# A change to a kernel

A Trainium2 kernel in raw Bass. Each change is traced through the code before it is run; then its result is given, and at the end why.

## The inputs

From the reference program:

~~~python
kernel_name = 'mk_vit_tower_d1_tok_img512_r4_bef040'
~~~

The reference program's inputs, by name, type and shape:

~~~text
x: float32 [128, 3, 224, 224]
L0_tok_W: float32 [128, 2352]
L0_tok_b: float32 [128]
L0_tok_class_token: float32 [1, 128]
L0_tok_pos_embed: float32 [65, 128]
L0_attn_W_ih: float32 [512, 128]
L0_attn_W_hh: float32 [512, 128]
L0_attn_b_ih: float32 [512]
L0_attn_b_hh: float32 [512]
L0_ffn_router_w: float32 [16, 128]
L0_ffn_router_b: float32 [16]
L0_ffn_w1: float32 [16, 512, 128]
L0_ffn_b1: float32 [16, 512]
L0_ffn_w2: float32 [16, 128, 512]
L0_ffn_b2: float32 [16, 128]
~~~

## The kernel

This version passes the check below. Parts that the changes do not touch are left out, as marked.

~~~python
from contextlib import ExitStack
import numpy as np
import concourse.bass as bass
from concourse import mybir
P = 128
B, C, IMG, GRID, HID = 128, 3, 224, 8, 128
PATCH = IMG // GRID
IN_D = C * PATCH * PATCH
T = GRID * GRID + 1
KC = IN_D // P
KREST = IN_D - KC * P
KBIAS = 64
KS = 8
E, FF = 16, 512
FC = FF // P
TOKENS = T * B
HALVES = 2
ROWS = HALVES * P
CAP = TOKENS + ROWS
TILES_B = (2 * TOKENS - E) // ROWS + E
ROW = HID + 2
EPS = 1e-5
W_SCALE = 1024.0
G_SCALE = 256.0
E_SCALE = 256.0
PIECE = 256
PIECES = E * 2 * FF // PIECE
TWICE = 16
NE = 7
UG = 8
SIZES = [8] * 6 + [6, 4, 4, 3]
EARLY_GROUPS = 6
THIN = 4
THREE = 3
EARLY = 32
SINGLE_IN, SINGLE_DOWN = 16, 5
AHEAD = 64
assert EARLY <= -(-(2 * P * sum(SIZES[:EARLY_GROUPS]) - E * (ROWS - 1)) // ROWS)
NX = 4
NPOS = 4
NP = 24
NO_ROW = float(1 << 20)
CHUNK = 6
EARLIER, BETWEEN, AHEAD_OF_END = 5, 6, 3
FIRST_SPAN, SECOND_SPAN = 32, 54
CHUNKS = [(t, min(CHUNK, T - t)) for t in range(0, BETWEEN * CHUNK, CHUNK)]
CHUNKS += [(t, min(CHUNK, T - t)) for t in range(BETWEEN * CHUNK, T, CHUNK)]
NB = 4
FIRST_IN = EARLY + E
SECOND_IN = (2 * P * SECOND_SPAN - E) // ROWS + E
BACK_AT = (52, 57, 62, 67, 71, 74)
assert EARLIER * CHUNK <= FIRST_SPAN and (BETWEEN + AHEAD_OF_END) * CHUNK <= SECOND_SPAN
assert (2 * P * FIRST_SPAN - E) // ROWS + E <= FIRST_IN
NO = 12
C_ID, C_TRI, C_ONE, C_IOTA, C_EBASE, C_TOK, C_BSC, C_POW, C_J = np.cumsum([0, P, P, P, UG * E, E, T, 4, 1]).tolist()
C_END = C_J + 1
def constants():
    c = np.zeros((P, C_END), np.float32)
    c[:, C_ID:C_TRI] = np.eye(P)
    c[:, C_TRI:C_ONE] = np.triu(np.ones((P, P)), 1)
    c[:, C_ONE:C_IOTA] = 1.0
    c[:, C_IOTA:C_EBASE] = np.tile(np.arange(E) - E, UG)
    c[:, C_EBASE:C_TOK] = np.arange(E) * CAP
    c[:, C_TOK:C_BSC] = 2 * (T * np.arange(P)[:, None] + np.arange(T))
    c[:, C_POW] = -0.5
    c[:, C_BSC:C_POW] = [0.5, 0.5, 1.0, 0.5]
    c[:, C_J] = ROWS * np.arange(P)
    return c
def tower(nc, x, w, w_rest, cls, pos, w_ih, w_hh, b_ih, b_hh, rw, rb, we, b1, b2, const, out):
    F32, F16, I32 = mybir.dt.float32, mybir.dt.float16, mybir.dt.int32
    ALU, ACT, AX = mybir.AluOpType, mybir.ActivationFunctionType, mybir.AxisListType
    ctx = ExitStack()
    with ctx:
        def sb(name, shape, dt=F32):
            return ctx.enter_context(nc.sbuf_tensor(name, shape, dt))
        def sem(name):
            return ctx.enter_context(nc.semaphore(name))
        sent = nc.dram_tensor("sent", [E * CAP + ROWS, ROW], F32, kind="Internal").ap()
        back = nc.dram_tensor("back", [2 * TOKENS, HID], F32, kind="Internal").ap()
# ... lines 80 to 86 left out
        def piece_of_field(words):
            spent[0] += words
            return field[:, spent[0] - words:spent[0]]
        def chunks_of_field():
            return piece_of_field(KS * P // 2).bitcast(F16).rearrange("p (a b) -> p a b", a=KS)
# ... lines 92 to 104 left out
        late = ex_lo[:, E // 2:E, :, :].rearrange("p e m f -> p (e m f)").bitcast(F32)
# ... lines 106 to 123 left out
        GATE_AT = (1, 0, 4, 2)
# ... lines 125 to 131 left out
        ynT = sb("ynT", [HID, 2, B])
        pay = sb("pay", [P, NP, ROW])
        lg = sb("lg", [P, T, E])
        top = sb("top", [P, 2, T])
# ... lines 136 to 147 left out
        slotf = sb("slotf", [P, 2, UG])
        slot_own = sb("slot_own", [P, 4, 2, UG], I32)
        sums = sb("sums", [P, 2, 5 * E])
        whole = sb("whole", [P, 2, E], I32)
# ... lines 152 to 154 left out
        over = sb("over", [P, 3 * E])
# ... lines 156 to 166 left out
        def part(words):
            used[0] += words
            return arena[:, used[0] - words:used[0]]
# ... lines 170 to 176 left out
        pair = [ctx.enter_context(nc.psum_tensor(f"pair{i}", [P, 1024], F32)) for i in range(4)]
# ... lines 178 to 182 left out
        def ps_hT(t):
            return ps_h[:, 0:P] if t < T - 1 else ps_T[:, 0:P]
        def ps_logits(a, b):
            return ps_logit[:, a * E:b * E]
        def alternates(j, single):
            return j >= single and j % 2 == 1
        def previous(j, single):
            return max([i for i in range(j) if alternates(i, single) == alternates(j, single)], default=None)
        def ps_in(j):
            return bank[6 if alternates(j, SINGLE_IN) else 0][:, 0:ROWS]
        def ps_down(j):
            return bank[4 if alternates(j, SINGLE_DOWN) else 1][:, 0:HALVES * HID]
        def ps_up(n, half):
            return bank[(3, 7, 2, 5)[2 * (n % 2) + half]]
        def ps_ranks(g, a, b):
            return (ps_rank[:, a * E:b * E] if ready(g) <= AHEAD else ps_logit[:, (UG + a) * E:(UG + b) * E])
        ps_plan = (ps_rank[:, (UG + 1) * E:], ps_logit[:, (UG + 1) * E:])
        first_in, weights_in = sem("first_in"), sem("weights_in")
# ... lines 201 to 216 left out
        h_ps, h1_done = sem("h_ps"), sem("h1_done")
        yn_done = sem("yn_done")
        yT_ps, yT_done = sem("yT_ps"), sem("yT_done")
        logit_ps = sem("logit_ps")
        r_logits, r_dve, r_rank = sem("r_logits"), sem("r_dve"), sem("r_rank")
        ids_done = sem("ids_done")
        sent_done = [sem(f"sent_done{i}") for i in range(NP)]
        ex_in = [sem(f"ex_in{i}") for i in range(NE)]
        ex_hi_done, ex_lo_done = sem("ex_hi_done"), sem("ex_lo_done")
# ... lines 226 to 239 left out
        add_a, add_b, scaled_second = sem("add_a"), sem("add_b"), sem("scaled_second")
        out_done = sem("out_done")
        N_FIRST, N_WEIGHTS, N_CONST = 2, 4, 3
        R_MASK, R = 12, 16
        GROUPS = len(SIZES)
        STARTS = np.cumsum([0] + SIZES).tolist()
        def slots(step, tile, steps_first=False):
            for n in range(-5, AHEAD + TILES_B + 4):
                if n <= AHEAD or steps_first:
                    step(n)
                if n >= AHEAD - 3:
                    tile(n - AHEAD)
                if n > AHEAD and not steps_first:
                    step(n)
        def tiles_planned(eng, j):
            if j == 0:
                eng.wait_ge(early_done, 2)
            if j == EARLY:
                eng.wait_ge(late_done, 2)
        def place(t):
            g = max(i for i in range(GROUPS) if STARTS[i] <= t)
            return g, t - STARTS[g]
        def quick(g):
            return SIZES[g] < UG
        def slot_of(t, usual, *late):
            return t + usual if t < T - len(late) else late[t - T + len(late)]
        def shifts(t):
            return slot_of(t, 1, AHEAD + 2)
        def transposes_y(t):
            return slot_of(t, 2, AHEAD + 2, AHEAD + 3)
        def logits_at(t):
            return slot_of(t, 2, AHEAD + 3, AHEAD + 4)
        def starting(g):
            return logits_at(STARTS[g + 1] - 1) + 1
        def pieces_at(g):
            return starting(g) + (1 if starting(g) >= AHEAD else 0)
        def slots_taken(g):
            return 2 if quick(g) else 6 if g < THIN else 4
        def ready(g):
            return pieces_at(g) + slots_taken(g)
        def routed(g):
            return ready(g) + (1 if g < THIN else 0)
        def token_at(slots, n):
            return next((t for t in range(max(n - 5, 0), min(n, T - 1) + 1) if slots(t) == n), -1)
        def send_slots():
            slots, n, room = {}, 0, 0
            for t in range(T):
                for choice in range(2):
                    first = routed(place(t)[0]) + 1
                    if first > n or room == 0:
                        n = max(first, n + 1)
                        room = 2 if n < PIECES - TWICE else 3 if n < AHEAD else 4
                    slots.setdefault(n, []).append((t, choice))
                    room -= 1
            return slots
        PLAN_A, PLAN_B = ready(EARLY_GROUPS - 1), ready(GROUPS - 1)
        assert PLAN_A + 7 <= AHEAD - 3 and PLAN_B + 8 <= AHEAD + EARLY - 3
        def pieces_of(n):
            first = 2 * n if n < TWICE else n + TWICE
            return [p for p in range(first, first + (2 if n < TWICE else 1)) if 0 <= p <= PIECES - 1]
        def through(eng, s, t):
            eng.wait_ge(s, (t + 1))
        SOFTMAX = ((0, FIRST_SPAN, ready(3) + 4), (FIRST_SPAN, SECOND_SPAN, ready(6) + 2))
        LOADS = {**{at: m for m, at in enumerate(BACK_AT)}, 76: 6, 78: 7, 80: 8}
        STORES = {at + 9: m for m, at in enumerate(BACK_AT)}
        SINGLY, TWO = ((0,), (1,), (2,), (3,), (4, 5)), ((0, 1), (2, 3), (4, 5))
        SCALED = {at + 2 + k: (m, i) for m, at in enumerate(BACK_AT) for k, i in enumerate(SINGLY if m < 3 else TWO)}
        ADDED = {at + 4 + k: (m, i) for m, at in enumerate(BACK_AT) for k, i in enumerate(TWO)}
        SUMMED = {at + 7 + k: (m, k) for m, at in enumerate(BACK_AT) for k in range(2)}
        def tiles_landed(eng, tiles):
            for q in range(NO):
                eng.wait_ge(y_out[q], 16 * HALVES * len(range(q, tiles, NO)))
        def norms(n):
            there = [k for k, t in ((0, n + 2), (1, n - 1)) if 0 <= t <= T - 1]
            return slice(there[0], there[-1] + 1) if there else None
        def normed(n):
            return (n + 3)
        def rows_of(region, row):
            return region[bass.ds(row, ROWS), :].rearrange("(p a) w -> p a w", a=HALVES)
        def rows_sent(eng, t):
            eng.wait_ge(sent_done[t % NP], (t // NP + 1) * 32)
        def patches_in(eng, t):
            eng.wait_ge(x_in[(t - 1) % NX], ((t - 1) // NX + 1) * 32)
        block = ctx.enter_context(nc.Block())
        @block.sync
        def _(sp):
            at_row, at_expert, at_pad = (sp.alloc_register(name) for name in ("at_row", "at_expert", "at_pad"))
            def load_patches(t):
                q = (t - 1) % NX
                row = (t - 1) * IN_D
                here = x[bass.ds(row, KC * P), :].rearrange("(p c) b -> p c b", c=KC)
                if t <= 2:
                    sp.dma_start(xraw[q][:, KS:KC, :], here[:, KS:KC, :]).then_inc(x_in[q], 16)
                else:
                    sp.dma_start(xraw[q][:, 0:KC, :], here).then_inc(x_in[q], 16)
                sp.dma_start(xraw[q][0:KREST, KC, :], x[bass.ds(row + KC * P, KREST), :]
                             ).then_inc(x_in[q], 16)
                if t <= 2:
                    sp.dma_start(xraw[q][:, 0:KS, :], here[:, 0:KS, :]).then_inc(x_head[q], 16)
            sp.wait_ge(ones_in, 1)
            load_patches(1)
            for dst, src in ((h0[:, 3, :], cls.partition_broadcast(P)), (cst[:, :], const)):
                sp.dma_start(dst, src).then_inc(first_in, 16)
            def step(n):
                t = n + 6
# ... lines 345 to 352 left out
                if 0 <= t <= T - 1:
                    if t >= NPOS:
                        through(sp, h0_done, t - NPOS)
                    sp.dma_start(posr[:, t % NPOS, :],
                                 pos[bass.ds(t, 1), :].rearrange("a h -> (a h)").partition_broadcast(P)
                                 ).then_inc(pos_in[t % NPOS], 16)
                if n == -4:
# ... lines 360 to 365 left out
                for piece in pieces_of(n + 2):
                    if piece >= NE:
                        through(sp, ex_lo_done, piece - NE)
                    sp.dma_start(ex_raw[:, piece % NE, :], we[:, bass.ds(piece * PIECE, PIECE)]
                                 ).then_inc(ex_in[piece % NE], 16)
                if n == 10:
                    sp.wait_ge(setup_dve, 2)
                    sp.dma_start(rows_of(sent, E * CAP), pad[:, :, :]).then_inc(pads, 16)
                e = n - PLAN_B - 4
                if 0 <= e <= E - 1:
                    if e == 0:
                        sp.wait_ge(pad_rows, 1)
                    sp.reg_load(at_pad, padi[0:1, e:e + 1])
                    row = sp.snap(at_pad, min_val=0, max_val=E * CAP - ROWS)
                    sp.dma_start(rows_of(sent, row), pad[:, :, :]).then_inc(pads, 16)
            def load_back(m):
                t, size = CHUNKS[m]
                if m >= NB:
                    through(sp, add_b, m - NB)
                sp.dma_start(bk[m % NB][:, 0:2 * size, :], back.rearrange("(b r) h -> b r h", r=2 * T)
                             [:, 2 * t:2 * (t + size), :]).then_inc(bk_in[m % NB], 16)
            def store_out(m):
                t, size = CHUNKS[m]
                through(sp, add_b, m)
                sp.dma_start(out[:, t:t + size, :], h1[:, t:t + size, :]).then_inc(out_done, 16)
            def step_b(n):
                j = n + 3
                if 0 <= j <= TILES_B - 1:
                    if j == 0:
                        sp.wait_ge(tok_done, (T - 1 - 3))
                        sp.wait_ge(lo_done, (T - 1 - 3))
                        for t in range(STARTS[EARLY_GROUPS] - NP, STARTS[EARLY_GROUPS]):
                            rows_sent(sp, t)
                    if j == EARLY:
                        for t in range(T - NP, T):
                            rows_sent(sp, t)
                        sp.wait_ge(pads, 16 * (E + 1))
# ... lines 403 to 406 left out
                    sp.reg_load(at_row, tabi[0:1, 1, j:j + 1])
                    row = sp.snap(at_row, min_val=0, max_val=E * CAP)
                    sp.dma_start(xt[j % 4], rows_of(sent, row)).then_inc(xt_in[j % 4], 16)
                j = n + 1
                if 0 <= j <= TILES_B - 1:
# ... lines 412 to 418 left out
                    sp.dma_start(b2r[:, j % 4, :],
                                 b2[bass.ds(e, 1), :].rearrange("a h -> (a h)").partition_broadcast(P)
                                 ).then_inc(b2_in[j % 4], 16)
                if n in STORES:
# ... lines 423 to 432 left out
            tiles_landed(sp, TILES_B)
            for m in range(BETWEEN + AHEAD_OF_END, len(CHUNKS)):
                load_back(m)
            for m in range(BETWEEN, len(CHUNKS)):
                store_out(m)
            sp.wait_ge(out_done, 16 * len(CHUNKS))
        @block.scalar
        def _(act):
# ... lines 441 to 452 left out
            def split(t, a, b):
                q, r = (t - 1) % NX, (t - 1) % 2
                return act.activation(xhi[r][:, a:b, :], xraw[q][:, a:b, :], ACT.Copy)
            def recurrent_weights():
                act.wait_ge(first_in, 16 * N_FIRST)
                act.wait_ge(weights_in, 16 * N_WEIGHTS)
                act.activation(wih_hi[:, :, :], wih, ACT.Copy, scale=G_SCALE)
                act.activation(whh_hi[:, :, :], whh, ACT.Copy, scale=0.5 * G_SCALE)
                act.activation(tri16[:, :], cst[:, C_TRI:C_ONE], ACT.Copy)
                act.activation(ones16[:, :], cst[:, C_ONE:C_IOTA], ACT.Copy).then_inc(setup_act, 1)
            def step(n):
# ... lines 464 to 473 left out
                if t >= 0:
                    through(act, yT_ps, t)
                    if t >= 2:
                        through(act, logit_ps, t - 2)
# ... lines 478 to 497 left out
                if t >= 0:
# ... lines 499 to 501 left out
                    act.activation(pay[:, t % NP, 0:HID], h1[:, t, :], ACT.Identity, bias=shift2[:, t % 2:t % 2 + 1],
                                   scale=rstd[:, 1:2]).then_inc(yn_done, 1)
                t = n + 2
                if 0 <= t <= T - 1:
# ... lines 506 to 509 left out
                for p in pieces_of(n):
                    act.wait_ge(ex_in[p % NE], (p // NE + 1) * 16)
                    flat_hi = ex_hi[:, :, :, :].rearrange("p e m f -> p (e m f)")
                    piece = ex_raw[:, p % NE, :]
                    act.activation(flat_hi[:, bass.ds(p * PIECE, PIECE)], piece, ACT.Copy, scale=E_SCALE)
                    act.activation(piece, piece, ACT.Copy, scale=E_SCALE).then_inc(ex_hi_done, 1)
                for k, (t0, t1, at) in enumerate(SOFTMAX):
                    if n == at + 1:
                        exponents(k, t0, t1)
            def exponents(k, t0, t1):
                act.wait_ge(under, 2 * (k + 1))
                act.activation(lg[:, t0:t1, :], lg[:, t0:t1, :], ACT.Exp)
                act.activation(top[:, 1, t0:t1], top[:, 1, t0:t1], ACT.Exp).then_inc(exp_done, 1)
            def scale_second(m, which):
                t, size = CHUNKS[m]
                act.wait_ge(bk_in[m % NB], 16 * (m // NB + 1))
                for i in which:
                    last = act.activation(bk[m % NB][:, 2 * i + 1, :], bk[m % NB][:, 2 * i + 1, :], ACT.Identity,
                                          scale=gates[:, 1, t + i:t + i + 1])
                if which[-1] == size - 1:
                    last.then_inc(scaled_second, 1)
            def gelu(n, half, e):
                act.wait_ge(up_ps, 2 * n + half + 1)
                up = ps_up(n, half)
                for i in range(2):
                    cols = slice(i * ROWS, (i + 1) * ROWS)
                    last = act.activation(up[:, cols], up[:, cols], ACT.Gelu,
                                          bias=b1s[:, bass.ds(e * FC + 2 * half + i, 1)], scale=1.0 / E_SCALE)
                last.then_inc(gelu_done, 1)
            def round_off(n):
                act.wait_ge(gelu_done, 2 * n + 2)
                if n >= 4:
                    through(act, down_ps, n - 4)
                act.activation(hhi[n % 4], pair[n % 2][:, :], ACT.Copy).then_inc(hhi_done, 1)
            def step_b(n):
                if 0 <= n <= TILES_B - 1:
                    tiles_planned(act, n)
                    act.reg_load(expert_of, tabi[0:1, 0, n:n + 1])
                    e = act.snap(expert_of, min_val=0, max_val=E - 1)
                    gelu(n, 0, e)
                    gelu(n, 1, e)
                    round_off(n)
                if n in SCALED:
                    if SCALED[n] == (0, (0,)):
                        act.wait_ge(gate_done, 3)
                    scale_second(*SCALED[n])
            slots(step, step_b)
            for m in range(BETWEEN, BETWEEN + AHEAD_OF_END):
                scale_second(m, range(CHUNKS[m][1]))
            exponents(2, SECOND_SPAN, T)
            act.wait_ge(gate_done, 6)
            for m in range(BETWEEN + AHEAD_OF_END, len(CHUNKS)):
                scale_second(m, range(CHUNKS[m][1]))
        @block.vector
        def _(dve):
# ... lines 565 to 577 left out
            def constants_in():
                dve.memset(sums[:, :, :], 0.0)
                dve.memset(clipped[:, :], 0.0)
                dve.memset(bases[:, 2 * E:], float(E * CAP)).then_inc(tabs_clear, 1)
                dve.wait_ge(first_in, 16 * N_FIRST)
                dve.wait_ge(weights_in, 16 * N_WEIGHTS)
# ... lines 584 to 598 left out
            def step(n):
                t = n + 1
                if 0 <= t <= T - 1:
                    through(dve, xT_hi_done, t)
                    dve.tensor_tensor(xT_lo[:, t % 2, :], ps_T[:, 0:P], xT_hi[:, t % 2, :],
                                      ALU.subtract).then_inc(xT_lo_done, 1)
                for g in range(GROUPS):
                    if starting(g) == n:
                        route_logits(g, STARTS[g], SIZES[g])
                t0, t1 = n + 2, n - 1
                pre, post = 0 <= t0 <= T - 1, 0 <= t1 <= T - 1
# ... lines 610 to 637 left out
                if both:
                    ins.then_inc(moments, 1)
                    dve.wait_ge(moments, normed(n))
                    dve.tensor_scalar(veps[:, both], mv[:, both, 1], EPS, None, ALU.add).then_inc(veps_done, 1)
                if 0 <= n <= T - 1:
                    through(dve, gates_done, n)
# ... lines 644 to 646 left out
                    dve.scalar_tensor_tensor(c2, cab[:, 0, :], 0.5, cab[:, 1, :], ALU.mult, ALU.add).then_inc(c_done, 1)
                    routing(n)
                def shift_of(t):
                    dve.wait_ge(rstd_done, normed(t + 1))
                    dve.scalar_tensor_tensor(shift2[:, t % 2:t % 2 + 1], mv[:, 1, 0:1], -1.0, rstd[:, 1:2], ALU.mult,
                                             ALU.mult).then_inc(shift_done, 1)
                if pre and post:
                    shift_of(t1)
                if pre:
                    dve.wait_ge(rstd_done, normed(n))
                    if t0 >= 2:
                        through(dve, xT_ps, t0 - 2)
                    dve.tensor_scalar(xn[:, t0 % 2, :], src0, mv[:, 0, 0:1], rstd[:, 0:1], ALU.subtract,
                                      ALU.mult).then_inc(xn_done, 1)
                if 0 <= n <= T - 1:
                    through(dve, tc_done, n)
                    dve.scalar_tensor_tensor(h2_hi[:, n % 2, :], gate[:, 2, :], 1.0, tc[:, :], ALU.add,
                                             ALU.mult).then_inc(h_hi_done, 1)
                    dve.scalar_tensor_tensor(h2[:, n % 2, :], gate[:, 2, :], 1.0, tc[:, :], ALU.add,
                                             ALU.mult).then_inc(h_done, 1)
                    through(dve, h_hi_done, n)
                    through(dve, h_done, n)
                    dve.tensor_tensor(h2_lo[:, n % 2, :], h2[:, n % 2, :], h2_hi[:, n % 2, :],
                                      ALU.subtract).then_inc(h_lo_done, 1)
                    rest_of_choice(n)
                t = token_at(shifts, n)
                if t + 2 > T - 2:
                    shift_of(t)
                t = n + 4
                if 1 <= t <= T - 1:
                    q, r = (t - 1) % NX, (t - 1) % 2
                    dve.wait_ge(hi_done, t)
                    dve.tensor_tensor(xlo[r][:, :, :], xraw[q][:, 0:KS, :], xhi[r][:, :, :],
                                      ALU.subtract).then_inc(lo_done, 1)
                if n == -2:
                    constants_in()
                if n > T - 1:
                    routing(n)
                    rest_of_choice(n)
                if n == PLAN_B:
                    dve.wait_ge(r_dve, R * GROUPS)
                    dve.tensor_copy(padi[:, :], count[0:1, :]).then_inc(pad_rows, 1)
                for span, g in enumerate((3, 6)):
                    if n == ready(g) + 1:
                        dve.wait_ge(r_dve, g * R + R_MASK + 2)
                        whole_tiles(plan_a, span)
                for late in (False, True):
                    k = n - (PLAN_B if late else PLAN_A)
                    if 0 <= k <= (6 if late else 8):
                        plan_piece(k, late)
                for k, (t0, t1, at) in enumerate(SOFTMAX):
                    if n == at:
                        below_most(t0, t1)
            class Group:
                def __init__(self, g, t0, m, count):
                    self.g, self.m, self.count = g, m, count
                    self.L = lg[:, t0:t0 + m, :]
                    self.D, self.K, self.L2, self.iota = (
                        a[:, 0:m, :] for a in (below, cand, rest, cst[:, C_IOTA:C_EBASE].rearrange(
                            "p (t e) -> p t e", e=E)))
                    self.OH = [oh[:, k, 0:m, :] for k in range(2)]
                    self.most = [top[:, k, t0:t0 + m] for k in range(2)]
                    self.which = (tag[:, t0:t0 + m, 1], second[:, 0:m])
                def by(self, ins):
                    ins.then_inc(r_dve, 1)
                    self.count += 1
                def seen(self):
                    dve.wait_ge(r_dve, self.g * R + self.count)
                def wide(self, row):
                    return row.unsqueeze(2).to_broadcast([P, self.m, E])
                def find(self, k, q):
                    def most():
                        self.by(dve.tensor_reduce(self.most[k], q, AX.X, ALU.max))
                    def less():
                        self.by(dve.tensor_tensor(self.D, q, self.wide(self.most[k]), ALU.subtract))
                    def candidates():
                        self.by(dve.scalar_tensor_tensor(lines(self.K), lines(self.D), 0.0, lines(self.iota),
                                                         ALU.is_ge, ALU.mult))
                    def first():
                        self.by(dve.tensor_reduce(self.which[k], self.K, AX.X, ALU.min))
                    def mask():
                        self.by(dve.tensor_tensor(self.OH[k], self.iota, self.wide(self.which[k]), ALU.is_equal))
                    return most, less, candidates, first, mask
                def without_first(self):
                    self.by(dve.scalar_tensor_tensor(lines(self.L2), lines(self.OH[0]), -1e30, lines(self.L),
                                                     ALU.mult, ALU.add))
                def both(self):
                    self.by(dve.tensor_tensor(mask16[:, 0:self.m, :], self.OH[0], self.OH[1], ALU.add))
                def choose(self, a, b):
                    steps = (*self.find(0, self.L), self.without_first, *self.find(1, self.L2), self.both)
                    assert len(steps) == R_MASK
                    for step in steps[a:b]:
                        if self.g >= 1 or self.count >= 1:
                            self.seen()
                        step()
            def lines(a):
                return a.rearrange("p t e -> p (t e)")
            def route_logits(g, t0, m):
                dve.wait_ge(logit_ps, (t0 + m))
                if g == 0:
                    dve.wait_ge(const_in, 16 * N_CONST)
                dve.tensor_tensor(lg[:, t0:t0 + m, :], ps_logits(0, m).rearrange("p (t e) -> p t e", e=E),
                                  rbs[:, 0:m, :], ALU.add).then_inc(r_logits, 1)
            def route_choice(g, t0, m, a, b):
                through(dve, r_logits, g)
                Group(g, t0, m, a).choose(a, b)
            def route_ranks(g, t0, m):
                r = Group(g, t0, m, R_MASK)
                dve.wait_ge(r_rank, (g + 1))
                r.by(dve.tensor_tensor(rank[:, 0:m, :], ps_ranks(g, 0, m).rearrange("p (t e) -> p t e", e=E),
                                       count[:, :].unsqueeze(1).to_broadcast([P, m, E]), ALU.add))
                r.seen()
                r.by(dve.tensor_tensor(count[:, :], count[:, :], ps_ranks(g, m, m + 1), ALU.add))
            def route_slots(g, t0, m):
                r = Group(g, t0, m, R_MASK + 2)
                r.seen()
                r.by(dve.tensor_tensor(own[:, :, 0:m, :], rank[:, 0:m, :].unsqueeze(1).to_broadcast([P, 2, m, E]),
                                       oh[:, :, 0:m, :], ALU.mult))
                r.seen()
                if g >= 1:
                    dve.wait_ge(ids_done, g)
                r.by(dve.tensor_reduce(slotf[:, :, 0:m], own[:, :, 0:m, :], AX.X, ALU.add))
                assert r.count == R
            def rest_of_choice(n):
                for g in range(GROUPS):
                    k, steps = n - pieces_at(g), R_MASK // slots_taken(g)
                    if 0 <= k < slots_taken(g) and steps > THREE:
                        route_choice(g, STARTS[g], SIZES[g], k * steps + THREE, (k + 1) * steps)
            def routing(n):
                for g in range(GROUPS):
                    if ready(g) == n:
                        route_ranks(g, STARTS[g], SIZES[g])
                    if routed(g) == n:
                        route_slots(g, STARTS[g], SIZES[g])
                for g in range(GROUPS):
                    k, steps = n - pieces_at(g), R_MASK // slots_taken(g)
                    if 0 <= k < slots_taken(g):
                        route_choice(g, STARTS[g], SIZES[g], k * steps, k * steps + min(steps, THREE))
            done = {False: 0, True: 0}
            LEFT = 2 * E
            ENDS = (1, 0)
            SHIFT = ROWS.bit_length() - 1
            expert, offset, first_row, second_half, third_half = (tab1[:, k:k + 1] for k in range(5))
            def by(late, ins):
                ins.then_inc(plan_b if late else plan_a, 1)
                done[late] += 1
            def seen(late):
                dve.wait_ge(plan_b if late else plan_a, done[late])
            def tiles_of(row, late, more, less):
                by(late, dve.scalar_tensor_tensor(whole[:, 0, :], count[:, :], float(more), less, ALU.add,
                                                  ALU.subtract))
                seen(late)
                by(late, dve.tensor_scalar(whole[:, 1, :], whole[:, 0, :], SHIFT, SHIFT, ALU.logical_shift_right,
                                           ALU.logical_shift_left))
                seen(late)
                by(late, dve.tensor_copy(row, whole[:, 1, :]))
                seen(late)
            def whole_tiles(s, span):
                tiles_of(ceiled[:, span, :], False, ROWS - 1, cst[:, C_EBASE:C_TOK])
            def plan_piece(k, late):
                m = TILES_B - EARLY if late else EARLY
# ... lines 808 to 814 left out
                def prefix(rounds):
                    for i in rounds:
                        there, here = sums[:, i % 2], sums[:, (i + 1) % 2]
                        by(late, dve.tensor_tensor(here[:, LEFT:LEFT + entries], there[:, LEFT:LEFT + entries],
                                                   there[:, LEFT - 2 ** i:LEFT + entries - 2 ** i], ALU.add))
                        seen(late)
                if k == 0:
                    if late:
                        tiles_of(lengths[:, 2 * E:], late, ROWS - 1, base[2])
                    else:
                        dve.wait_ge(r_dve, R * EARLY_GROUPS)
                        dve.wait_ge(tabs_clear, 1)
                        tiles_of(taken[:, 0:E], late, 0, cst[:, C_EBASE:C_TOK])
# ... lines 828 to 841 left out
                if k == 3:
                    prefix(range(3, 6 if late else 5))
                    by(late, dve.tensor_scalar(over[:, 0:entries], ends, start, None, ALU.is_le))
                    seen(late)
                if k == 4:
# ... lines 847 to 856 left out
                if k == 5:
                    if late:
                        dve.wait_ge(plan_read, 1)
                    for a, column in enumerate((expert, first_row)):
                        dve.tensor_scalar(diagonals[:, a, 0:m], cst[:, C_ID:C_ID + m], column, None,
                                          ALU.mult).then_inc(plan_diagonals, 1)
                if k == 6:
# ... lines 864 to 867 left out
                    dve.wait_ge(plan_read, 1 + late)
                    by(late, dve.tensor_scalar(tabi[:, 0, j0:j0 + m], tabj[0:1, 0, j0:j0 + m], float(E - 1), None,
                                               ALU.min))
                    dve.tensor_scalar(tabi[:, 1, j0:j0 + m], tabj[0:1, 1, j0:j0 + m], float(E * CAP), None,
                                      ALU.min).then_inc(late_done if late else early_done, 1)
                    seen(late)
                    dve.tensor_scalar(tabj[:, 0, j0:j0 + m], tabj[:, 0, j0:j0 + m], float(E - 1), -float(E), ALU.min,
                                      ALU.add).then_inc(late_done if late else early_done, 1)
                if k == 7:
                    by(late, dve.tensor_scalar(clipped[:, 1:], ends, float(EARLY * ROWS), None, ALU.min))
                    seen(late)
                    by(late, dve.tensor_tensor(taken[:, :], clipped[:, 1:], clipped[:, 0:2 * E], ALU.subtract))
# ... lines 880 to 891 left out
            def remainder(n):
                through(dve, hhi_done, n)
                dve.tensor_tensor(hlo[n % 4], pair[n % 2][:, :], hhi[n % 4], ALU.subtract).then_inc(hlo_done, 1)
            def step_b(n):
# ... lines 896 to 926 left out
                if n == TILES_B // 2:
                    below_most(SECOND_SPAN, T)
                if 0 <= n - TILES_B // 2 - 2 <= 2:
                    gates_of(0, n - TILES_B // 2 - 2, 0, SECOND_SPAN)
                if n in ADDED:
                    if ADDED[n][1][0] == 0:
# ... lines 933 to 937 left out
            def below_most(t0, t1):
                dve.tensor_tensor(lg[:, t0:t1, :], lg[:, t0:t1, :],
                                  top[:, 0, t0:t1].unsqueeze(2).to_broadcast([P, t1 - t0, E]),
                                  ALU.subtract).then_inc(under, 1)
                dve.tensor_tensor(top[:, 1, t0:t1], top[:, 1, t0:t1], top[:, 0, t0:t1], ALU.subtract
                                  ).then_inc(under, 1)
            def gates_of(span, k, t0, t1):
                if k == 0:
                    dve.wait_ge(exp_done, 2 + span)
                    dve.tensor_reduce(total[:, t0:t1], lg[:, t0:t1, :], AX.X, ALU.add).then_inc(gate_done, 1)
                if k == 1:
                    dve.wait_ge(gate_done, 3 * span + 1)
                    dve.reciprocal(gates[:, 0, t0:t1], total[:, t0:t1]).then_inc(gate_done, 1)
                if k == 2:
                    dve.wait_ge(gate_done, 3 * span + 2)
                    dve.tensor_tensor(gates[:, 1, t0:t1], top[:, 1, t0:t1], gates[:, 0, t0:t1], ALU.mult
                                      ).then_inc(gate_done, 1)
            def add_first(m, which):
                t, size = CHUNKS[m]
                dve.wait_ge(bk_in[m % NB], 16 * (m // NB + 1))
                for i in which:
                    ins = dve.scalar_tensor_tensor(h1[:, t + i, :], bk[m % NB][:, 2 * i, :],
                                                   gates[:, 0, t + i:t + i + 1], h1[:, t + i, :], ALU.mult, ALU.add)
                if which[-1] == size - 1:
                    ins.then_inc(add_a, 1)
            def add_second(m, a, b):
                t, size = CHUNKS[m]
                through(dve, add_a, m)
                through(dve, scaled_second, m)
                here = h1[:, t + a:t + b, :]
                ins = dve.tensor_tensor(here, here, bk[m % NB].rearrange("p (i k) h -> p i k h", k=2)[:, a:b, 1, :],
                                        ALU.add)
                if b == size:
                    ins.then_inc(add_b, 1)
            slots(step, step_b)
            for m in range(BETWEEN, len(CHUNKS)):
                if m == BETWEEN + AHEAD_OF_END:
                    for k in range(3):
                        gates_of(1, k, SECOND_SPAN, T)
                    dve.wait_ge(gate_done, 6)
                add_first(m, range(CHUNKS[m][1]))
                add_second(m, 0, CHUNKS[m][1])
        @block.gpsimd
        def _(pool):
            sends = send_slots()
            def step(n):
                for piece in pieces_of(n - 1):
                    through(pool, ex_hi_done, piece)
                    flat_hi = ex_hi[:, :, :, :].rearrange("p e m f -> p (e m f)")
                    flat_lo = ex_lo[:, :, :, :].rearrange("p e m f -> p (e m f)")
                    here = bass.ds(piece * PIECE, PIECE)
                    pool.tensor_tensor(flat_lo[:, here], ex_raw[:, piece % NE, :], flat_hi[:, here],
                                       ALU.subtract).then_inc(ex_lo_done, 1)
                both = norms(n)
                if both and n <= AHEAD:
                    power(n, both)
                for g in range(GROUPS):
                    if routed(g) + 1 == n:
                        pool.wait_ge(r_dve, (g + 1) * R)
                        if g >= 4:
                            for k in range(STARTS[g - 4], STARTS[g - 3]):
                                rows_sent(pool, k)
                        m, a = SIZES[g], STARTS[g] % NP
                        pool.tensor_copy(slot_own[:, g % 4, :, 0:m], slotf[:, :, 0:m]).then_inc(ids_done, 1)
                        for k in range(STARTS[g], STARTS[g + 1]):
                            if k >= NP:
                                rows_sent(pool, k - NP)
                        pool.tensor_copy(pay[:, a:a + m, HID:ROW], tag[:, STARTS[g]:STARTS[g + 1], :]
                                         ).then_inc(tagged, 1)
                for i, (t, choice) in enumerate(sends.get(n, ())):
                    if both and n > AHEAD and i == 1:
                        power(n, both)
                    g, col = place(t)
                    if choice == 0:
                        pool.wait_ge(ids_done, (g + 1))
                        through(pool, tagged, g)
                        through(pool, yn_done, t)
                    pool.indirect_dma_start(
                        sent, bass.IndirectOffsetOnAxis(ap=slot_own[:, g % 4, choice, col:col + 1], axis=0),
                        pay[:, t % NP, :], None, bounds_check=E * CAP - 1, oob_is_err=False
                    ).then_inc(sent_done[t % NP], 16)
                if both and n > AHEAD and len(sends.get(n, ())) < 2:
                    power(n, both)
            def power(n, both):
                pool.wait_ge(veps_done, normed(n))
                if n - 1 >= 1:
                    through(pool, yn_done, n - 2)
                pool.tensor_tensor(rstd[:, both], veps[:, both],
                                   cst[:, C_POW:C_POW + 1].to_broadcast([P, both.stop - both.start]),
                                   ALU.pow).then_inc(rstd_done, 1)
            def step_b(n):
                j = n - 3
                if 0 <= j <= TILES_B - 1:
                    through(pool, dst_done, j)
                    through(pool, y_done, j)
                    for k in range(HALVES):
                        pool.indirect_dma_start(back, bass.IndirectOffsetOnAxis(ap=dsti[j % NO][:, k:k + 1], axis=0),
                                                yo[j % NO][:, k, :], None, bounds_check=2 * TOKENS - 1,
                                                oob_is_err=False).then_inc(y_out[j % NO], 16)
            slots(step, step_b, steps_first=True)
        @block.tensor
        def _(pe):
            pe.wait_ge(setup_act, 1)
            ident = cst[:, C_ID:C_TRI]
            def project(t, a, b):
                bank_of, q, r = ps_tok[t % 2][:, 0:HID], (t - 1) % NX, (t - 1) % 2
                for c in range(a, b):
                    if c < KS:
                        parts = [(l[r][:, c, :], w_[:, c, :]) for l, w_ in ((xhi, whi), (xhi, wlo), (xlo, whi))]
                    else:
                        rows = slice(0, P if c < KC else KBIAS + 1)
                        parts = [(xraw[q][rows, c, :], ws[rows, c - KS, :])]
                    for k, (l, w_) in enumerate(parts):
                        last = pe.matmul(bank_of, l, w_, start=(c == KS and k == 0), stop=(c == KS - 1 and k == 2))
                return last
            def step(n):
                if 0 <= n <= T - 1:
                    if n >= 1:
                        through(pe, h_hi_done, n - 1)
                    here = ps_gate[n % 2]
                    for g in range(4):
                        for w_ in (whh_hi, whh_lo):
                            pe.matmul(here[:, g * B:(g + 1) * B], w_[:, g, :], h2_hi[:, (n - 1) % 2, :],
                                      start=False, stop=False, skip_group_check=True)
                    if n >= 1:
                        through(pe, h_lo_done, n - 1)
                    for g in range(4):
                        last = pe.matmul(here[:, g * B:(g + 1) * B], whh_hi[:, g, :], h2_lo[:, (n - 1) % 2, :],
                                         start=False, stop=True, skip_group_check=True)
                    last.then_inc(gates_ps, 1)
                t = n - 1
# ... lines 1069 to 1076 left out
                if t >= 0:
                    through(pe, yn_done, t)
                    if t == T - 2:
                        through(pe, h1_done, T - 1)
                    if 0 <= t + 3 <= T - 1:
                        through(pe, xT_lo_done, t + 3)
                    if t >= 1:
                        through(pe, yT_done, t - 1)
                    pe.transpose(ps_T[:, P:2 * P], pay[:, t % NP, 0:HID], ident).then_inc(yT_ps, 1)
                t = n + 1
                if 0 <= t <= T - 1:
# ... lines 1088 to 1093 left out
                    for g in range(4):
                        for k, (w_, r) in enumerate(((wih_hi, xT_hi), (wih_hi, xT_lo), (wih_lo, xT_hi))):
                            pe.matmul(ps_gate[t % 2][:, g * B:(g + 1) * B], w_[:, g, :], r[:, t % 2, :],
                                      start=(g == 0 and k == 0), stop=False, skip_group_check=True)
                def rank_of(g):
                    m = SIZES[g]
                    pe.wait_ge(r_dve, g * R + R_MASK)
                    if n > PLAN_A + 5 and n <= AHEAD:
                        pe.wait_ge(plan_read, 1)
                    pe.matmul(ps_ranks(g, 0, m), tri16[:, :], mask16[:, 0:m, :], start=True, stop=False,
                              skip_group_check=True)
                    for k in range(1, m + 1):
                        last = pe.matmul(ps_ranks(g, k, m + 1), ones16[:, :], mask16[:, 0:m + 1 - k, :],
                                         start=False, stop=(k == m), skip_group_check=True)
                    last.then_inc(r_rank, 1)
                for g in range(GROUPS):
                    if ready(g) == n <= AHEAD:
                        rank_of(g)
                def transpose_x():
                    t = n + 2
                    if 0 <= t <= T - 1:
                        if t == 0:
                            pe.wait_ge(first_in, 16 * N_FIRST)
                        through(pe, xn_done, t)
                        if t >= 4:
                            through(pe, yT_done, t - 4)
                        pe.transpose(ps_T[:, 0:P], xn[:, t % 2, :], ident).then_inc(xT_ps, 1)
                t = n + 3
                if 1 <= t <= T - 1:
                    for k in {1: (1, 2), 2: ()}.get(t, (t,)):
                        patches_in(pe, k)
                        if k > 2:
# ... lines 1126 to 1133 left out
                    project(t, 0, KS).then_inc(tok_done, 1)
                if n < 0 or t > T - 1:
                    transpose_x()
                t = token_at(logits_at, n)
                if t >= 0:
                    through(pe, yT_done, t)
                    g, col = place(t)
                    if t == 0:
                        pe.wait_ge(const_in, 16 * N_CONST)
                    elif col == 0:
                        through(pe, r_logits, g - 1)
                    for k in range(GROUPS):
                        if AHEAD < ready(k) < n:
                            pe.wait_ge(r_dve, k * R + R_MASK + 2)
                    pe.matmul(ps_logits(col, col + 1), ynT[:, t % 2, :], rws[:, :], start=True,
                              stop=True).then_inc(logit_ps, 1)
                for g in range(GROUPS):
                    if ready(g) == n > AHEAD:
                        rank_of(g)
                for late in (False, True):
                    if n == (PLAN_B if late else PLAN_A) + 5:
                        m = TILES_B - EARLY if late else EARLY
                        pe.wait_ge(plan_diagonals, 2 + 2 * late)
# ... lines 1157 to 1162 left out
            def step_b(n):
                j = n + 1
                if 0 <= j <= TILES_B - 1:
                    pe.wait_ge(xt_in[j % 4], (j // 4 + 1) * 16)
                    if j == 0:
                        through(pe, h0_done, T - 1)
                    if previous(j, SINGLE_IN) is not None:
                        through(pe, in_done, previous(j, SINGLE_IN))
                    elif j > 0:
# ... lines 1172 to 1175 left out
                if 0 <= n <= TILES_B - 1:
# ... lines 1177 to 1183 left out
                    for half in range(2):
# ... lines 1185 to 1188 left out
                        elif n == 0:
                            g = max(k for k in range(GROUPS) if ready(k) <= AHEAD)
                            pe.wait_ge(r_dve, g * R + R_MASK + 2)
                            pe.wait_ge(plan_read, 1)
                        else:
                            through(pe, h1_done, T - 2)
                        for i in range(2):
                            c = 2 * half + i
                            for k, (w_, r) in enumerate(((ex_hi, x_hi), (ex_hi, x_lo), (ex_lo, x_hi))):
                                w1 = w_[:, bass.ds(e, 1), 0, c * P:(c + 1) * P].rearrange("p a f -> p (a f)")
                                last = pe.matmul(ps_up(n, half)[:, i * ROWS:(i + 1) * ROWS], w1, r,
                                                 start=(k == 0), stop=(k == 2))
# ... lines 1201 to 1220 left out
def kernel(**inputs):
# ... lines 1222 to 1224 left out
    def whole(v):
        return np.ascontiguousarray(v)
# ... lines 1227 to 1249 left out
    args = {k: nc.dram_tensor(f"in_{k}", list(v.shape), mybir.dt.from_np(v.dtype), kind="ExternalInput").ap()
            for k, v in arrays.items()}
    out = nc.dram_tensor("out_tower", [B, T, HID], mybir.dt.float32, kind="ExternalOutput").ap()
# ... lines 1253 to 1256 left out
~~~

## The check

Each version is built for the chip and then run in the instruction-level simulator with its race detector on. The run must end, and the outputs must be finite and agree with the reference within bounds. A version can fail by a data race, a semaphore race, a deadlock, NaN or inf, wrong values, a read of memory that it has not written, or a refusal by the build. The simulator fills memory that was never written with NaN and refuses most reads of bytes that still belong to an earlier tile.

## Change 1, to the kernel above

~~~diff
--- before.py
+++ after.py
@@ -28,9 +28,9 @@
 TWICE = 16
 NE = 7
 UG = 8
-SIZES = [8] * 6 + [6, 4, 4, 3]
-EARLY_GROUPS = 6
-THIN = 4
+SIZES = [8] * 5 + [4, 4, 6, 4, 4, 3]
+EARLY_GROUPS = 7
+THIN = 0
 THREE = 3
 EARLY = 32
 SINGLE_IN, SINGLE_DOWN = 16, 5
@@ -292,14 +292,14 @@
                     slots.setdefault(n, []).append((t, choice))
                     room -= 1
             return slots
-        PLAN_A, PLAN_B = ready(EARLY_GROUPS - 1), ready(GROUPS - 1)
+        PLAN_A, PLAN_B = ready(EARLY_GROUPS - 1) + 2, ready(GROUPS - 1)
         assert PLAN_A + 7 <= AHEAD - 3 and PLAN_B + 8 <= AHEAD + EARLY - 3
         def pieces_of(n):
             first = 2 * n if n < TWICE else n + TWICE
             return [p for p in range(first, first + (2 if n < TWICE else 1)) if 0 <= p <= PIECES - 1]
         def through(eng, s, t):
             eng.wait_ge(s, (t + 1))
-        SOFTMAX = ((0, FIRST_SPAN, ready(3) + 4), (FIRST_SPAN, SECOND_SPAN, ready(6) + 2))
+        SOFTMAX = ((0, FIRST_SPAN, ready(3) + 4), (FIRST_SPAN, SECOND_SPAN, ready(7) + 2))
         LOADS = {**{at: m for m, at in enumerate(BACK_AT)}, 76: 6, 78: 7, 80: 8}
         STORES = {at + 9: m for m, at in enumerate(BACK_AT)}
         SINGLY, TWO = ((0,), (1,), (2,), (3,), (4, 5)), ((0, 1), (2, 3), (4, 5))
@@ -989,6 +989,10 @@
                     pool.tensor_tensor(flat_lo[:, here], ex_raw[:, piece % NE, :], flat_hi[:, here],
                                        ALU.subtract).then_inc(ex_lo_done, 1)
                 both = norms(n)
+                ahead = sends_ahead(n)
+                for t, choice in ahead:
+                    through(pool, yT_ps, n - 2)
+                    send(t, choice)
                 if both and n <= AHEAD:
                     power(n, both)
                 for g in range(GROUPS):
@@ -1004,20 +1008,26 @@
                                 rows_sent(pool, k - NP)
                         pool.tensor_copy(pay[:, a:a + m, HID:ROW], tag[:, STARTS[g]:STARTS[g + 1], :]
                                          ).then_inc(tagged, 1)
-                for i, (t, choice) in enumerate(sends.get(n, ())):
+                for i, (t, choice) in enumerate(sends.get(n, ())[len(ahead):]):
                     if both and n > AHEAD and i == 1:
                         power(n, both)
-                    g, col = place(t)
-                    if choice == 0:
-                        pool.wait_ge(ids_done, (g + 1))
-                        through(pool, tagged, g)
-                        through(pool, yn_done, t)
-                    pool.indirect_dma_start(
-                        sent, bass.IndirectOffsetOnAxis(ap=slot_own[:, g % 4, choice, col:col + 1], axis=0),
-                        pay[:, t % NP, :], None, bounds_check=E * CAP - 1, oob_is_err=False
-                    ).then_inc(sent_done[t % NP], 16)
+                    send(t, choice)
                 if both and n > AHEAD and len(sends.get(n, ())) < 2:
                     power(n, both)
+            def sends_ahead(n):
+                if n > AHEAD or len(sends.get(n, ())) < 3:
+                    return []
+                return [(t, choice) for t, choice in sends[n][:1] if routed(place(t)[0]) + 1 < n]
+            def send(t, choice):
+                g, col = place(t)
+                if choice == 0:
+                    pool.wait_ge(ids_done, (g + 1))
+                    through(pool, tagged, g)
+                    through(pool, yn_done, t)
+                pool.indirect_dma_start(
+                    sent, bass.IndirectOffsetOnAxis(ap=slot_own[:, g % 4, choice, col:col + 1], axis=0),
+                    pay[:, t % NP, :], None, bounds_check=E * CAP - 1, oob_is_err=False
+                ).then_inc(sent_done[t % NP], 16)
             def power(n, both):
                 pool.wait_ge(veps_done, normed(n))
                 if n - 1 >= 1:
~~~

### Trace

1. Diff, hunk by hunk.
 - `SIZES`, `EARLY_GROUPS`, `THIN`: 11 groups instead of 10, early groups 7, no six-slot group. This touches the schedule, `r_dve`, `ids_done`, `slot_own[g % 4]` and the `pay` tag columns.
 - `PLAN_A` gains 2.
 - `SOFTMAX` takes its second time from `ready(7)`.
 - Pool: `sends_ahead(n)` issues one send before `power`, behind `through(pool, yT_ps, n - 2)`.
 - Pool: the send body becomes `send(t, choice)`, and the remaining loop skips the sends already issued.

2. Sizes. 40+4+4+6+4+4+3 = 65 = T. STARTS = 0, 8, 16, 24, 32, 40, 44, 48, 54, 58, 62, 65. The `EARLY` assertion sums the first seven, 48 as before. Tag writes `pay[:, a:a + m]` with a = STARTS % 24 give 40→16..20, 44→20..24, 48→0..6, 54→6..10, 58→10..14, 62→14..17. None passes 24.

3. Schedule. `starting` = 10, 18, 26, 34, 42, 46, 50, 56, 60, 64, 69. `pieces_at` moves the last two to 65 and 70. `ready` = 14, 22, 30, 38, 46, 48, 52, 58, 62, 67, 72, and `routed` equals `ready`. PLAN_A = 52 + 2 = 54, as before (50 + 4). PLAN_B = 72. The assertions read 61 <= 61 and 80 <= 93.

4. Do neighbouring groups collide in `oh`, `mask16`, `rank` or `slotf`? At n = 46, group 4 does ranks and slots, and group 5 starts its choice. `routing` runs ranks and slots in its first loop and choices in its second, and `seen()` waits `r_dve` at 5*16 + 0 before group 5's first step. PE has finished with `mask16`, since `route_ranks` waits `r_rank` >= 5. `slotf` is held by `dve.wait_ge(ids_done, g)`: group 5 at slot 48 needs the Pool copy of group 4 at slot 47. Closed.

5. Sends. First slots are 15, 23, 31, 39, 47, 49, 53, 59, 63, 68, 73. Groups 0 to 3 fill 15..46 at two a slot. Group 4 takes 47 (t=32 twice), 48 (33,33,34), and so on to 52 (39,39,40). Groups 5 and 6 end at 57 with 46,47,47. Group 7 takes 59..62, group 8 63..65, group 9 68..69, group 10 73..74. Reuse of `slot_own[g % 4]`: group 8 at 63 waits rows of group 4, issued by 52; group 7 at 59 waits group 3, issued by 46. `rows_sent(k - NP)` for group 8 covers tokens 30..33, issued by 48. SP's first gather, at slot 61, waits tokens 24..47, issued by 57. No wait precedes its own producer on the queue.

6. Does the new `yT_ps` wait make a cycle with `power(n)`? Ahead sends fall at 48..57, 60, 61, 62 and 64; at 59 and 63 the first send's group has routed + 1 equal to n, so the list is empty. At n = 48 the wait is for token 46, whose transpose PE makes in step 48. That needs `yn_done` 46, which rests on `power(47)`, and `xT_lo_done` 49, which rests on `xn` of DVE step 47 and so also on `power(47)`. Nothing there needs `power(48)`. At n = 64 the wait is for token 62; PE has first passed tile 0's input at slot 63, fed by sends issued by 57. No cycle. The middle of PE's step is partly left out.

7. Does the ahead send keep its guards? `send` retains `ids_done`, `tagged` and `yn_done` for choice 0. At 53 the ahead send is (40, 1), after (40, 0) at 52 on the same queue. `routed + 1 < n` ensures that the copies ran in an earlier slot. The slice `[len(ahead):]` sends nothing twice. Closed.

8. `SOFTMAX`: the first is at 38 + 4 = 42, the second at 58 + 2 = 60, over tokens 32..53. Group 7 ends at token 53 and its choices end at slot 57, so `lg` is free. Both times equal the former ones.

9. Which other line names group 6? `for span, g in enumerate((3, 6)):` with `if n == ready(g) + 1` and `whole_tiles(plan_a, span)`. The diff leaves it. Formerly group 6 was the size-6 group, so `count` covered STARTS[7] = 54 tokens = `SECOND_SPAN`. Now group 6 ends at token 47: at slot 53 `count` covers 48 tokens, and `ceiled[:, 1, :]` rounds that up. The 54-token boundary is group 7. Span 0 with group 3 still covers 32.

10. What rests on `ceiled[:, 1]`? `lengths[:, 2 * E:]` is formed from `count + ROWS - 1` less `base[2]`, a third section of tiles after two earlier ones. `SECOND_IN = (2 * P * SECOND_SPAN - E) // ROWS + E` = 53 + 16 = 69 tiles: the number after which every row of the first 54 tokens should be out. The lines joining `ceiled` to `base`, and those in `step_b` that use `LOADS` with `SECOND_IN`, are left out; the names and the assertion `(BETWEEN + AHEAD_OF_END) * CHUNK <= SECOND_SPAN` (54 <= 54) state the contract.

11. With 48 tokens in the boundary, the first two sections hold at most 47 + 16 = 63 tiles. Rows of tokens 48..53 beyond the rounded-up part move to the third section, expert by expert, mixed with tokens 54..64. High experts' rows can then sit in tiles after 69. `load_back(8)` reads tokens 48..53 from `back` at tile step 80, before the final `tiles_landed(sp, TILES_B)`.

12. Does another wait order it? `through(sp, add_b, m - NB)` waits for chunk 4, done by DVE at tile step 79; that chain waits on no `y_out` of later tiles. Pool has then usually issued up to tile 76, so values may be right, yet issued is not landed: the Trainium skill's DMA page makes only the full completion semaphore count show landed data. With typical counts about 73 tiles hold rows, so some of tiles 69..72 carry rows of tokens 48..53 with no ordering to the read.

13. Is the total still sound? The third section only grows; per expert the tiles still end at the rounded-up count, so the tile bound of 80 holds and values stay finite when timing is kind.

14. Forecast: the send reordering and the group schedule close. The stale `(3, 6)` leaves chunk 8's read of `back` unordered against scatter writes of late tiles. A race is likelier to be reported than NaN from unwritten rows, since most writes will have landed by then. The doubt is in the unseen wait before that load.

Verdict before the run: it fails with a data race (chance of passing: 27 in 100).

### Result

The version failed with a data race.

~~~text
RaceCondition: Single-core race (core 0)
READ(back) without proper synchronization with prior op WRITE(back) that updates y_out9 to 176, but this READ only waited on y_out9 >= 160. Both are SDMA packets (numbered per (queue, engine) ring, over the whole run, in the order their producers registered them): prior is packet #268 on SWDGE queue 0 (qPoolDynamic) engine 0; current is packets on HWDGE queue of SP (qSPDynamicHW) engines 0,1,2,3,4,5,6,7,8,9,10,11,12,13,14,15 (#458 on engine 0): different DMA queues, and nothing but a waited semaphore orders packets across queues. Remedy: wait the earlier DMA's semaphore before issuing the late [cut]
Prior Instruction I-12458 :  PL DMACopy out=[dt.float32@back_set:[[128, 16640], [1, 128]]] in=[dt.float32@patches_set+3368:[[9728, 128], [1, 128]], dt.int32@patches_set+1058:[[9728, 128], [1, 1]], R[Pool_val_16639_12456]] queue=qPoolDynamic mode=Copy oob_is_err=False cce_op=AluOpType.bypass single_packet=False ant_dge_precooked=False  update:S[y_out9]+=16
Current Instruction I-2305 :  SP DMACopy wait:S[add_b]>=5 out=[dt.float32@field_set:[[6784, 128], [1, 1536]]] in=[dt.float32@back_set+12288:[[16640, 128], [1, 1536]]] queue=qSPDynamicHW mode=Copy oob_is_err=True cce_op=AluOpType.bypass single_packet=False ant_dge_precooked=True  update:S[bk_in0]+=16
~~~

## Trying a fix

Steps 9 to 12 found it. The SP read at offset 12288 is chunk 8 (2*48*128; `add_b` >= 5, `bk_in0`). Its `y_out9` >= 160 equals five tiles, the count for `SECOND_IN` = 69; the Pool write bringing 176 is tile 69's first half. Group 7 ends the 54 tokens.

~~~diff
--- before.py
+++ after.py
@@ -687,5 +687,5 @@
                     dve.wait_ge(r_dve, R * GROUPS)
                     dve.tensor_copy(padi[:, :], count[0:1, :]).then_inc(pad_rows, 1)
-                for span, g in enumerate((3, 6)):
+                for span, g in enumerate((3, 7)):
                     if n == ready(g) + 1:
                         dve.wait_ge(r_dve, g * R + R_MASK + 2)
~~~

With group 7, `whole_tiles` runs at slot 59 after `r_dve` >= 126, when `count` covers 54 tokens; group 8 adds its ranks only at 62. The first two sections then hold at most 69 tiles, so the existing count suffices. Slot 59 lies between early plan pieces, exactly as in the passing kernel. The remaining risk is a fault in the Pool reordering or in left-out lines that the first race hid; the former run built and reached a late read, which makes that unlikely. Chance of passing: 90 in 100.

The patched version passed the check.

The pass confirms that `(3, 7)` closes the race on `back`; the patched version was not run on a chip. The patch cures the fault and adds no wait: it puts the token boundary back at 54. It gives up no part of the change; the new sizes and the sends ahead of `power` stay. That `SECOND_IN` sets the wait before this load is a reading of left-out lines, though 160 agrees with it.

## Why change 1 failed

The Trainium skill's DMA page gives the rule: only a waited completion semaphore orders one DMA's write before another DMA's read, whether the two share a queue or, as here, do not. A wait counted in tiles protects a span of tokens only if the tile table puts all their rows within that count. Before the change, old group 6 ended at token 53, so the snapshot of `count` matched `SECOND_SPAN`. A chip is at risk too: the read can take rows of `back` before they land.

The trace in hindsight. The forecast was right, by the real cause. Step 9 decided it, with steps 10 to 12 carrying it to chunk 8. Step 8 is false where it says "Both times equal the former ones." Only the second does, 60. The first was 44, since old group 3 was under `THIN` = 4: 34 + 6 + 4; now it is 42. This does no harm, as the choices of group 3 end at slot 37. The use of `SECOND_IN` in step 10 rested on left-out lines; the message agrees with it, though any count from 58 to 69 tiles would give 160. It does show that the unseen wait doubted in step 14 does not cover tile 69. "about 73 tiles" in step 12 was an estimate. The patched version keeps the new sizes and the reordered sends and passes the check with them.

To carry over. When a table of group sizes is redrawn, look for every literal group index left outside the diff, and recompute the token boundary it stands for against the constants, such as `SECOND_SPAN`, from which later waits are counted.
